# A change to a kernel

A Trainium2 kernel in raw Bass. Each change is traced through the code before it is run; then its result is given, and at the end why.

## The inputs

From the reference program:

~~~python
kernel_name = 'mk_adaln_ffn_d2_seqx_r8_ae1ce8'
~~~

The reference program's inputs, by name, type and shape:

~~~text
x: float32 [64, 32, 512]
cond_128: float32 [64, 128]
fside_S_0: float32 [32]
L0_cond_W0: float32 [128, 128]
L0_cond_b0: float32 [128]
L0_cond_W1: float32 [128, 128]
L0_cond_b1: float32 [128]
L0_cond_W2: float32 [128, 8]
L0_cond_b2: float32 [8]
L0_cond_weight: float32 [8, 32, 32, 1]
L0_cond_bias_k: float32 [8, 32]
L0_ffn_gate_q: int32 [1376, 512]
L0_ffn_gate_scale: float32 [1376]
L0_ffn_gate_A: float32 [512, 32]
L0_ffn_gate_B: float32 [32, 1376]
L0_ffn_up_q: int32 [1376, 512]
L0_ffn_up_scale: float32 [1376]
L0_ffn_up_A: float32 [512, 32]
L0_ffn_up_B: float32 [32, 1376]
L0_ffn_down_q: int32 [512, 1376]
L0_ffn_down_scale: float32 [512]
L0_ffn_down_A: float32 [1376, 32]
L0_ffn_down_B: float32 [32, 512]
L1_cond_weight: float32 [32, 8, 9]
L1_cond_c_weight: float32 [32, 128]
L1_ffn_weight: float32 [512, 512]
~~~

## The kernel

This version passes the check below. Parts that the changes do not touch are left out, as marked.

~~~python
from contextlib import ExitStack
from concourse import mybir
F32 = mybir.dt.float32
F32R = mybir.dt.float32r
BF16 = mybir.dt.bfloat16
I32 = mybir.dt.int32
ACT = mybir.ActivationFunctionType
ALU = mybir.AluOpType
AX_X = mybir.AxisListType.X
P = 128
B, S, H = 64, 32, 512
TOKENS = B * S
I = 1376
# ... lines 14 to 19 left out
HC = H // P
IC = -(-I // P)
GROUPS = TOKENS // P
GB = P // S
TILE = 512
TILES = TOKENS // TILE
# ... lines 26 to 32 stand in the diff
OUTS = 4
WARM = (4, 2, 1, 6, 1, 2)
LRC = R * I // P
# ... lines 36 to 45 stand in the diff
ROUND_SCALE, ROUND_MIN = 2.0 ** 20, 1.5 * 2.0 ** 14
COND_WIDTHS = (B, P, P, EXPERTS, 1, 1, EXPERTS)
COND_AT = tuple(sum(COND_WIDTHS[:n]) for n in range(len(COND_WIDTHS)))
COND_COLS = sum(COND_WIDTHS)
OB = P // S
def width(ic):
    return min(P, I - ic * P)
def build(nc, x, cond_pack, cond_w, bias_k, gate_q, up_q, gate_s, up_s,
          lr_a, lr_b, down_q, down_s, down_a, down_b, conv_w, ctx_w, fside, ffn_w,
          batch_mask, ident_in, sel_in, turned, bias_row, lr_b_rows, out):
    with ExitStack() as ctx:
        def sb(name, shape, dt, stack=ctx):
            return stack.enter_context(nc.sbuf_tensor(name, shape, dt))
        def sem(name):
# ... lines 60 to 69 stand in the diff
        y_buf = sb("y_buf", [P, 2, H], F32)
        small = sb("small", [P, 10], F32)
        amax = sb("amax", [P, WMAX + HC], F32)
        x1_hi = sb("x1_hi", [P, HC, TILE], F32R)
        x1_lo = sb("x1_lo", [P, HC, TILE], F32R)
        down_w = sb("down_w", [P, IC, H], F32R)
        lr_b4 = sb("lr_b4", [P, 2, I], F32R)
# ... lines 77 to 83 left out
        b_buf = sb("b_buf", [P, 2, TILE], F32)
# ... lines 85 to 95 left out
        early = ExitStack()
# ... lines 97 to 112 left out
        stage_ctx_w = sb("stage_ctx_w", [P, S], F32, early)
        used = 4 * (COND_COLS + 2 * B + 3 * EXPERTS + B + 6 + S + S // OB * P + TILE + HC * 2 * R + P
                    + GB + GROUPS + S + S)
        pad_h = sb("pad_h", [P, (4 * IC * TILE - used) // 4 + 32], F32, early)
        stage_lr_b = sb("stage_lr_b", [P, 2, LRC], F32, early)
        lr_b_parts = sb("lr_b_parts", [P, 2, 2, LRC], F32R, early)
        warm_ones = sb("warm_ones", [P, TILE], BF16, early)
# ... lines 120 to 146 stand in the diff
        w_m16 = agg_b[:, TOKENS // 2 + H // 2:TOKENS // 2 + H].bitcast(BF16)
        w_plus = agg_b[:, TOKENS // 2 + H:TOKENS // 2 + 2 * H]
# ... lines 149 to 151 left out
        x_in = [sem(f"x_in{t}") for t in range(TILES)]
# ... lines 153 to 157 left out
        conv_in = sem("conv_in")
# ... lines 159 to 171 left out
        mix_ready, mix_saved, mix_rest = sem("mix_ready"), sem("mix_saved"), sem("mix_rest")
# ... lines 173 to 176 left out
        q_ready = sem("q_ready")
        scale_ready = sem("scale_ready")
# ... lines 179 to 185 stand in the diff
        p_mm, p_hi_ready, p_lo_ready = sem("p_mm"), sem("p_hi_ready"), sem("p_lo_ready")
        sel_mm, t4_hi_ready, t4_lo_ready = sem("sel_mm"), sem("t4_hi_ready"), sem("t4_lo_ready")
        q_mm, l_mm = sem("q_mm"), sem("l_mm")
        ag_ready, au_ready = sem("ag_ready"), sem("au_ready")
        g_ready, u_ready = sem("g_ready"), sem("u_ready")
        silu_ready, h_ready = sem("silu_ready"), sem("h_ready")
        h_hi_ready, h_lo_ready = sem("h_hi_ready"), sem("h_lo_ready")
        down_mm = sem("down_mm")
        pd_mm, pd_hi_ready, pd_lo_ready = sem("pd_mm"), sem("pd_hi_ready"), sem("pd_lo_ready")
        seld_mm = sem("seld_mm")
# ... lines 196 to 206 stand in the diff
        x_scale_ready = sem("x_scale_ready")
        v_ready, m_ready = sem("v_ready"), sem("m_ready")
# ... lines 209 to 216 left out
        def slot_width(n):
            kind, ic = slots[n]
# ... lines 219 to 221 left out
        def slot_dram(n):
            kind, ic = slots[n]
            a = {"gate": gate_q, "up": up_q, "down": down_q}[kind]
            return a[:, H * ic:H * ic + slot_width(n)]
        def slot_weights(n):
            kind, ic = slots[n]
            w = {"gate": gate_w[:], "up": up_w[:], "down": down_w[:].rearrange("p c n -> p (c n)")}[kind]
            return w[:, H * ic:H * ic + slot_width(n)]
        def bank(ic, n):
            return 4 * (ic % 2) + n
        split_buf = [a_buf[:, 1, :], b_buf[:, 1, :], a_buf[:, 0, :], b_buf[:, 0, :]]
        pa = [h_hi[:, IC - 2, :], h_lo[:, IC - 2, :]]
        high_rows, low_rows = (slice(0, 64), slice(64, P)), (slice(64, P), slice(0, 64))
        t4 = [h_hi[:, IC - 1, :], h_lo[:, IC - 1, :]]
# ... lines 236 to 244 stand in the diff
            return sum(fused(e) == by_act for e in range(g))
        def wait_evicted(engine, g):
# ... lines 247 to 251 left out
            if n >= OUTS and g == steps[n][0]:
                engine.wait_ge(out_done[n % OUTS], 16 * (n // OUTS))
# ... lines 254 to 268 stand in the diff
        def _(sp):
            sp.dma_start(cond_in_sb[:], cond_pack).then_inc(cond_in, 16)
# ... lines 271 to 280 left out
            sp.dma_start(x_nat[:, 0:TG, :], x_tile(x, 0)).then_inc(x_in[0], 16)
# ... lines 282 to 287 left out
            sp.dma_start(lr_b_rows.rearrange("m v r (c n) -> (r c) m v n", n=LRC),
                         plain(lr_b_parts[:])).then_inc(lrb_stored, 16)
# ... lines 290 to 292 left out
            for half in range(2):
                sp.dma_start(plain(lr_b4[half * 2 * R:(half + 1) * 2 * R]),
                             lr_b_rows.rearrange("m v r n -> (v r) m n")).then_inc(lrb_laid, 16)
            for n in range(6, RING):
                load_slot(n)
            sp.dma_start(stage_sel[:], sel_in).then_inc(sel_w_in, 16)
# ... lines 299 to 305 stand in the diff
            for n in range(RING, 2 * IC):
                load_slot(n)
            sp.dma_start(x_nat[:, TG:2 * TG, :], x_tile(x, 1)).then_inc(x_in[1], 16)
            for n in range(2 * IC, 3 * IC):
                load_slot(n)
            sp.wait_ge(q_ready, 3 * IC)
# ... lines 312 to 320 stand in the diff
                    sp.wait_ge(q_mm, 2 * TILES * IC)
# ... lines 322 to 329 stand in the diff
                    sp.wait_ge(cond_mm, TILES * HC)
                    sp.dma_start(ffn_f, ffn_w).then_inc(ffn_in, 16)
                store(g)
            for g in range(XT):
                load(g)
            for j in range(TG):
                for g in range(CONV_FROM[j] + XT, min(CONV_FROM[j] + CONV_AFTER[j] + XT, GROUPS)):
                    if j == TG - 1 and g == GROUPS - 3:
                        store(GROUPS - 1)
                    load(g)
                if j < TG - 1:
                    store((TILES - 1) * TG + j)
            for n, (g, k) in enumerate(steps):
                for e in range(g, g + k):
                    wait_evicted(sp, e)
                sp.dma_start(out[g * P:(g + k) * P, :].rearrange("(k p) h -> p k h", p=P),
                             o_buf[:, n % OUTS, 0:k * H].rearrange("p (k h) -> p k h", k=k)
# ... lines 347 to 350 left out
        def _(pe):
            mm = nc.tensor.matmul
# ... lines 353 to 358 left out
            mm(ps[:, 0, 0:B], w0_sb, cond_sb, start=True, stop=True).then_inc(h0_mm, 1)
            keep_clock(WARM[1])
            pe.wait_ge(h0_act, 1)
            mm(ps[:, 1, 0:B], w1_sb, h0[:], start=True, stop=True).then_inc(h1_mm, 1)
            keep_clock(WARM[2])
            pe.wait_ge(h1_act, 1)
            mm(ps[0:B, 2, 0:EXPERTS], h1[:], w2_sb, start=True, stop=True).then_inc(logit_mm, 1)
# ... lines 366 to 371 left out
            for o in range(S // OB):
                last = mm(ps[:, MIX_BANK, o * B:(o + 1) * B], cond_w_sb[:, o, :], att_t[:], start=True, stop=True)
            last.then_inc(mix_mm, 1)
# ... lines 375 to 378 left out
            mm(ps[0:B, 2, 0:S], att_t[:], bias_k_sb[:], start=True, stop=True).then_inc(row_mm, 1)
            def condition(t):
                pe.wait_ge(x_in[t], 16)
                for c in range(HC):
                    to = FIRST_BANK[c] if t == 0 else c
                    if to == MIX_BANK:
                        pe.wait_ge(mix_saved, 1)
                    for g in range(t * TG, (t + 1) * TG):
                        last = mm(ps[:, to, (g % TG) * P:(g % TG + 1) * P], x_nat[:, g, c * P:(c + 1) * P],
                                  mix[:, g, :], start=True, stop=True)
                    last.then_inc(cond_mm, 1)
# ... lines 390 to 399 left out
            def down(t, j):
                if j == 0:
                    pe.wait_ge(u_ready, t * IC + IC - 1)
                    if t == 0:
                        pe.wait_ge(down_ready, 1)
                if j >= 2:
                    pe.wait_ge(y_ready, t * TG + j - 1)
                for ic in range(IC):
                    k = width(ic)
                    if j == 0:
                        pe.wait_ge(h_lo_ready, t * IC + ic + 1)
                        if t == 0:
                            pe.wait_ge(q_ready, 2 * IC + ic + 1)
# ... lines 413 to 416 left out
                    for part in (h_hi, h_lo):
# ... lines 418 to 421 left out
                        last = mm(ps[:, 4 + j % 2, :], part[0:k, ic, j * P:(j + 1) * P], down_w[0:k, ic, :],
# ... lines 423 to 425 left out
                last.then_inc(down_mm, 1)
                if j > 0:
                    down_low_rank(t, j)
            def quantised_chunk(t, ic, m, c):
# ... lines 430 to 433 left out
                for part in (x1_hi, x1_lo):
                    last = mm(ps[0:k, bank(ic, 2 * m), :], w[:, H * ic + c * k:H * ic + (c + 1) * k],
                              part[:, c, :], start=c == 0 and part is x1_hi, stop=c == HC - 1 and part is x1_lo)
                if c == HC - 1:
                    last.then_inc(q_mm, 1)
# ... lines 439 to 441 left out
            def low_rank(t, ic, m):
                mm(ps[0:width(ic), bank(ic, 2 * m + 1), :], lr_b4[:, m, ic * P:ic * P + width(ic)], t4[m],
                   start=True, stop=True).then_inc(l_mm, 1)
            def spread(diagonal, to, mm_sem):
                pe.wait_ge(diagonal, 1)
                mm(ps[:, to, 0:P], ones[:], diag[:], start=True, stop=True).then_inc(mm_sem, 1)
# ... lines 448 to 471 stand in the diff
            def context():
                pe.wait_ge(conv_in, 4 * 16)
                for m in range(2):
                    last = mm(ps[m * B:(m + 1) * B, 3, 0:S], cond_sb, stage_ctx_w[:], start=True, stop=True)
                last.then_inc(ctx_mm, 1)
            for t in range(TILES):
# ... lines 478 to 481 left out
                for c in range(HC):
                    pe.wait_ge(x1_hi_ready, t * HC + c + 1)
                    pe.wait_ge(x1_lo_ready, t * HC + c + 1)
                    for part in (x1_hi, x1_lo):
                        last = mm(ps[:, bank(0, 1), :], lr_a_w[:, c].rearrange("p m v r -> p (m v r)"),
                                  part[:, c, :], start=c == 0 and part is x1_hi,
                                  stop=c == HC - 1 and part is x1_lo)
                    if c == HC - 1:
                        last.then_inc(p_mm, 1)
# ... lines 491 to 502 left out
                if t > 0:
                    pe.wait_ge(y_ready, t * TG)
                for m in range(2):
                    mm(ps[:, bank(1, 2 * m + 1), :], sel[:], pa[m], start=True, stop=True).then_inc(sel_mm, 1)
# ... lines 507 to 520 left out
                for ic in range(2, IC):
                    for m in range(2):
                        pe.wait_ge((g_ready, u_ready)[m], t * IC + ic - 1)
# ... lines 524 to 530 left out
                for j in range(TG):
                    down(t, j)
                    if t + 1 < TILES and j == TG - 2:
                        if t == 0:
                            pe.wait_ge(mix_rest, OB * GB)
                        condition(t + 1)
                    if t == TILES - 1:
                        for n in range(CONV_AFTER[j]):
                            convolve(CONV_FROM[j] + n)
            spread(x_diag, 6, x_row_mm)
            pe.wait_ge(wq_step, W_STEPS * HC)
            def add_input(g):
                if g >= 8:
                    wait_evicted(pe, g - 8)
                mm(ps[:, g % 8, :], diag[:], x_nat[:, g, :], start=True, stop=False)
            pe.wait_ge(x_scale_ready, 6)
            pe.wait_ge(x2_ready, GROUPS)
            if fused(0):
                add_input(0)
            for n, (g0, k) in enumerate(steps):
                pe.wait_ge(q_fp8_ready, n + 1)
                for g in range(g0, g0 + k):
                    if not fused(g) and g >= 8:
                        wait_evicted(pe, g - 8)
                    for c in range(HC):
                        last = mm(ps[:, g % 8, :], by_chunk(q_fp8[:, n % 2], k)[:, c, (g - g0) * P:(g - g0 + 1) * P],
                                  ffn_q[:, c * H:(c + 1) * H], start=c == 0 and not fused(g), stop=c == HC - 1)
                    last.then_inc(ffn_mm, 1)
# ... lines 559 to 562 left out
        def _(act):
            copy, activation = ACT.Copy, nc.scalar.activation
# ... lines 565 to 578 left out
            activation(lr_a_w[:, :, :, 0, :], stage_lr_a[:], copy).then_inc(lra_hi, 1)
            act.wait_ge(lrb_in, 16)
            activation(lr_b_parts[:, :, 0, :], stage_lr_b[:], copy).then_inc(lrb_hi, 1)
            act.wait_ge(mix_mm, 1)
            act.wait_ge(mix_zero, 1)
            for q in range(2, OB):
                for b in range(GB):
                    last = activation(*mix_cells(ps[:, MIX_BANK, :], q, b, 0, TG), copy)
            last.then_inc(mix_ready, 1)
            def split_high(t, c):
                act.wait_ge(xs_ready, t * HC + c + 1)
                activation(x1_hi[:, c, :], split_buf[c], copy).then_inc(x1_hi_ready, 1)
            def split_mixed(t):
                for c in range(HC):
                    split_high(t, c)
            def x_a_high(t):
                act.wait_ge(p_mm, t + 1)
                for m, rows in enumerate(high_rows):
                    activation(pa[m][rows], ps[rows, bank(0, 1), :], copy, scale=LR_SCALE).then_inc(p_hi_ready, 1)
# ... lines 598 to 604 stand in the diff
            x_a_high(0)
# ... lines 606 to 612 stand in the diff
                activation(down_b4[:], stage_down_b[:], copy).then_inc(down_hi, 1)
            def repeated_high(t):
                for m in range(2):
                    act.wait_ge(sel_mm, 2 * t + m + 1)
# ... lines 617 to 623 stand in the diff
            def down_parts_high(t):
                act.wait_ge(pd_mm, t + 1)
                activation(pd[0:2 * R, :], ps[0:2 * R, 6, :], copy, scale=LR_SCALE).then_inc(pd_hi_ready, 1)
            def down_high(t):
                act.wait_ge(seld_mm, t + 1)
                activation(t4d[:], ps[:, 7, :], copy).then_inc(t4d_hi_ready, 1)
            def h_high(t, ic):
                n = t * IC + ic
# ... lines 632 to 650 stand in the diff
                else:
                    act.wait_ge(scale_ready, 2)
                for ic in range(IC):
                    n = t * IC + ic
                    k = width(ic)
                    act.wait_ge(q_mm, 2 * n + 1)
# ... lines 657 to 660 left out
                    act.wait_ge(q_mm, 2 * n + 2)
                    activation(b_buf[0:k, ic % 2, :], ps[0:k, bank(ic, 2), :], copy,
# ... lines 663 to 665 left out
                    if t == 0 and ic == 2:
# ... lines 667 to 674 stand in the diff
                    activation(a_buf[0:k, ic % 2, :], a_buf[0:k, ic % 2, :], ACT.Silu).then_inc(silu_ready, 1)
                    if t == 0 and 4 <= ic < 4 + OB:
                        spread_rest(ic - 4)
                    if t == TILES - 1 and W_SPREAD <= ic < W_SPREAD + HC:
# ... lines 679 to 683 left out
                        activation(w_abs16, ffn_f[:, c * H:(c + 1) * H], ACT.Abs,
                                   scale=w_round).then_inc(w_abs, 1)
                h_high(t, IC - 1)
                down_parts_high(t)
                for j in range(TG):
                    if j == 0 and t < TILES - 1:
# ... lines 690 to 707 stand in the diff
                activation(by_chunk(v16[:, n % 2], k), t_t[:, :, g * P:(g + k) * P], ACT.Abs,
                           scale=x_round).then_inc(v_ready, 1)
            def evict(n, g0, k):
                for g in range(g0, g0 + k):
                    wait_o_free(act, n, g)
                    if fused(g):
                        act.wait_ge(ffn_mm, g + 1)
                        activation(o_rows(n, g), ps[:, g % 8, :], copy, scale=out_scale).then_inc(o_act, 1)
# ... lines 716 to 725 left out
        def _(pool):
            nc.gpsimd.memset(mix[:], 0.0).then_inc(mix_zero, 1)
            pool.wait_ge(row_ready, 1)
            nc.gpsimd.dma_start(bias_row, row_sb).then_inc(row_stored, 16)
# ... lines 730 to 739 stand in the diff
                    k = width(ic)
# ... lines 741 to 755 stand in the diff
            v.memset(ones[:], 1.0).then_inc(const_set, 1)
# ... lines 757 to 759 left out
            v.tensor_tensor(logits[:], ps[0:B, 2, 0:EXPERTS], b2_sb, ALU.add).then_inc(soft, 1)
            dve.wait_ge(soft, 1)
            v.tensor_reduce(stat[:, 0:1], logits[:], AX_X, ALU.max, negate=True).then_inc(soft, 1)
# ... lines 763 to 775 left out
            v.tensor_tensor(lr_a_w[:, :, :, 1, :], stage_lr_a[:], plain(lr_a_w[:, :, :, 0, :]),
                            ALU.subtract).then_inc(lra_ready, 1)
            dve.wait_ge(lrb_hi, 1)
            v.tensor_tensor(lr_b_parts[:, :, 1, :], stage_lr_b[:], plain(lr_b_parts[:, :, 0, :]),
                            ALU.subtract).then_inc(lrb_ready, 1)
            dve.wait_ge(mix_mm, 1)
            dve.wait_ge(mix_zero, 1)
            for q in range(2):
                for b in range(GB):
                    last = v.tensor_copy(*mix_cells(ps[:, MIX_BANK, :], q, b, 0, TG))
            last.then_inc(mix_ready, 1)
            def convert(n):
                dve.wait_ge(q_in[n % RING], 16 * (n // RING + 1))
                v.tensor_scalar(slot_weights(n), slot(n), Q_ZERO, None, ALU.subtract).then_inc(q_ready, 1)
            def split_mixed(t):
                for c in range(HC):
                    dve.wait_ge(cond_mm, t * HC + c + 1)
                    v.tensor_tensor(split_buf[c], ps[:, FIRST_BANK[c] if t == 0 else c, :], agg_b[:, t * TILE:(t + 1) * TILE],
                                    ALU.add).then_inc(xs_ready, 1)
# ... lines 795 to 799 left out
            def split_low(t, c):
                dve.wait_ge(x1_hi_ready, t * HC + c + 1)
                v.tensor_tensor(x1_lo[:, c, :], split_buf[c], plain(x1_hi[:, c, :]),
                                ALU.subtract).then_inc(x1_lo_ready, 1)
            def x_a_low(t):
                for m in range(2):
                    dve.wait_ge(p_hi_ready, 2 * t + m + 1)
                    v.scalar_tensor_tensor(pa[m][low_rows[m]], ps[high_rows[m], bank(0, 1), :], LR_SCALE,
                                           plain(pa[m][high_rows[m]]), ALU.mult, ALU.subtract).then_inc(p_lo_ready, 1)
            dve.wait_ge(row_mm, 1)
            v.tensor_copy(row_sb, ps[0:B, 2, 0:S]).then_inc(row_ready, 1)
# ... lines 811 to 820 left out
            dve.wait_ge(conv_in, 4 * 16)
            dve.wait_ge(ctx_mm, 1)
            v.tensor_tensor(y_buf[:, 0, 0:S], ps[:, 3, 0:S], stage_side[:], ALU.add).then_inc(ctx_sum, 1)
            dve.wait_ge(ctx_sum, 1)
            v.tensor_tensor(y_buf[:, 1, 0:P].rearrange("p (b o) -> p b o", b=GB),
                            y_buf[:, 0, 0:S].unsqueeze(1).to_broadcast([P, GB, S]),
                            stage_mask[:, 0:GB].unsqueeze(2).to_broadcast([P, GB, S]), ALU.mult).then_inc(ctx_full, 1)
# ... lines 828 to 832 left out
            def down_b_low():
                dve.wait_ge(down_hi, 2)
                for q in (1, 3):
                    rows = slice(q * S, (q + 1) * S)
                    last = v.tensor_tensor(down_b4[rows, :], stage_down_b[rows, :], plain(down_b4[rows, :]),
# ... lines 838 to 846 stand in the diff
            def down_scaled(t, j):
                n = t * TG + j
                dve.wait_ge(down_mm, n + 1)
                if n >= 2:
                    dve.wait_ge(x2_ready, n - 1)
                v.tensor_tensor(y_buf[:, j % 2, :], ps[:, 4 + j % 2, :], down_sb[:], ALU.mult).then_inc(yq_ready, 1)
            def down_parts_low(t):
                dve.wait_ge(pd_hi_ready, t + 1)
                v.scalar_tensor_tensor(pd[2 * R:P, :], ps[0:2 * R, 6, :], LR_SCALE, plain(pd[0:2 * R, :]), ALU.mult,
                                       ALU.subtract).then_inc(pd_lo_ready, 1)
            def down_low(t):
                dve.wait_ge(t4d_hi_ready, t + 1)
                v.tensor_tensor(t4d[64:P, :], ps[64:P, 7, :], plain(t4d[64:P, :]), ALU.subtract).then_inc(
                    t4d_lo_ready, 1)
            def down_sum(t, j):
                n = t * TG + j
                dve.wait_ge(down_l_mm, n + 1)
                dve.wait_ge(yq_ready, n + 1)
                v.tensor_tensor(y_buf[:, j % 2, :], ps[:, 6 + j % 2, :], y_buf[:, j % 2, :],
                                ALU.add).then_inc(y_ready, 1)
            def diagonal(col, largest, done):
                dve.wait_ge(largest, 1)
                v.tensor_scalar(diag[:], ident[:], amax[:, col:col + 1], None, ALU.mult).then_inc(done, 1)
            def scale_from(row_mm, at, largest, inverse, steps_done):
                dve.wait_ge(row_mm, 1)
                v.tensor_reduce(largest, ps[:, at, 0:P], AX_X, ALU.max).then_inc(steps_done, 1)
# ... lines 873 to 881 left out
            def weight_largest():
                dve.wait_ge(wmax_part, HC)
                v.tensor_reduce(amax[:, XMAX + 1:XMAX + 2], amax[:, WMAX:WMAX + HC], AX_X, ALU.max).then_inc(wmax, 1)
# ... lines 885 to 891 left out
            def round_weight(n):
# ... lines 893 to 899 left out
                elif n % W_STEPS == 1:
                    v.scalar_tensor_tensor(w_plus, w, w_scale, w_m16, ALU.mult, ALU.add).then_inc(wq_step, 1)
                elif n % W_STEPS == 2:
                    v.tensor_tensor(w_m16, w_plus, w_m16, ALU.subtract).then_inc(wq_step, 1)
                else:
# ... lines 905 to 919 stand in the diff
                    x_a_low(t)
                for m in range(2):
                    dve.wait_ge(t4_hi_ready, 2 * t + m + 1)
                    v.tensor_tensor(t4[m][64:P], ps[64:P, bank(1, 2 * m + 1), :], plain(t4[m][64:P]),
                                    ALU.subtract).then_inc(t4_lo_ready, 1)
                for ic in range(IC):
# ... lines 926 to 939 left out
                    v.tensor_tensor(a, ps[0:k, bank(ic, 1), :], a, ALU.add).then_inc(g_ready, 1)
                    dve.wait_ge(au_ready, n + 1)
                    dve.wait_ge(l_mm, 2 * n + 2)
                    v.tensor_tensor(b, ps[0:k, bank(ic, 3), :], b, ALU.add).then_inc(u_ready, 1)
                    dve.wait_ge(silu_ready, n + 1)
                    dve.wait_ge(u_ready, n + 1)
                    v.tensor_tensor(a, a, b, ALU.mult).then_inc(h_ready, 1)
                    if t == TILES - 1:
# ... lines 948 to 954 left out
                        if ic >= W_SPREAD:
                            first = W_EACH * (ic - W_SPREAD)
                            for n in range(first, min(first + W_EACH, W_STEPS * HC)):
                                round_weight(n)
                if t == 0:
                    for later in range(EARLY + 2 * IC, 3 * IC):
                        convert(later)
                if t == TILES - 1:
# ... lines 963 to 969 stand in the diff
                    down_scaled(t, j)
                    if j == 0:
                        if t == 0:
                            dve.wait_ge(row_in, 16)
                        if t == TILES - 1:
                            for n in range(CONV_AFTER[0]):
# ... lines 976 to 978 left out
                    if j == 2 and t + 1 < TILES:
                        split_mixed(t + 1)
                    if t == TILES - 1 and 0 < j < TG - 1:
                        for n in range(CONV_AFTER[j]):
                            conv_sum(CONV_FROM[j] + n)
# ... lines 984 to 992 stand in the diff
            v.tensor_reduce(amax[:, XMAX:XMAX + 1], amax[:, 0:XMAX], AX_X, ALU.max).then_inc(xmax, 1)
            diagonal(XMAX, xmax, x_diag)
# ... lines 995 to 1012 left out
            def add_round(n, g, k):
                dve.wait_ge(m_ready, n + 1)
                v.scalar_tensor_tensor(by_chunk(v_plus[:, n % 2], k), t_t[:, :, g * P:(g + k) * P], x_scale,
                                       by_chunk(m16[:, n % 2], k), ALU.mult, ALU.add).then_inc(v_plus_ready, 1)
            def subtract(n, g, k):
# ... lines 1018 to 1020 left out
                v.tensor_tensor(q_fp8[:, n % 2, 0:k * H], v_plus[:, n % 2, 0:k * H], m16[:, n % 2, 0:k * H],
                                ALU.subtract).then_inc(q_fp8_ready, 1)
            def output(n, g0, k):
                for g in range(g0, g0 + k):
                    wait_o_free(dve, n, g)
                    if not fused(g):
                        dve.wait_ge(ffn_mm, g + 1)
                        v.scalar_tensor_tensor(o_rows(n, g), ps[:, g % 8, :], out_scale, x_nat[:, g, :],
                                               ALU.mult, ALU.add).then_inc(o_dve, 1)
# ... lines 1030 to 1039 left out
def kernel(x, cond_128, fside_S_0, L0_cond_W0, L0_cond_b0, L0_cond_W1, L0_cond_b1, L0_cond_W2, L0_cond_b2,
# ... lines 1041 to 1060 left out
    for at, w in zip(COND_AT, (a(cond_128).T, a(L0_cond_W0), a(L0_cond_W1), a(L0_cond_W2), a(L0_cond_b0)[:, None],
                               a(L0_cond_b1)[:, None], broadcast(L0_cond_b2, B))):
        cond_pack[:w.shape[0], at:at + w.shape[1]] = w
    w = a(L1_cond_weight)
    conv_w = np.zeros((S, PHASES, SHIFTS, PHASES, S), w.dtype)
# ... lines 1066 to 1077 left out
    arrays = {
# ... lines 1079 to 1088 left out
        "ffn_w": a(L1_ffn_weight)[order][:, order].reshape(HC, P, H).transpose(1, 0, 2).reshape(P, -1),
        "batch_mask": batch_mask, "ident": np.eye(P, dtype=np.float32), "sel": sel,
    }
    arrays = {f"in_{k}": np.ascontiguousarray(v) for k, v in arrays.items()}
    nc = bacc.Bacc("TRN2", target_bir_lowering=False, num_devices=1, dynamic_dma_scratch_size=1024)
# ... lines 1094 to 1100 stand in the diff
    r = run_bass_kernel_spmd(nc, [arrays], core_ids=[0])
    result = np.empty((TOKENS, H), np.float32)
    result[:, order] = r.results[0]["out"]
    return result.reshape(B, S, H)
~~~

## The check

Each version is built for the chip and then run in the instruction-level simulator with its race detector on. The run must end, and the outputs must be finite and agree with the reference within bounds. A version can fail by a data race, a semaphore race, a deadlock, NaN or inf, wrong values, a read of memory that it has not written, or a refusal by the build. The simulator fills memory that was never written with NaN and refuses most reads of bytes that still belong to an earlier tile.

## Change 1, to the kernel above

~~~diff
--- before.py
+++ after.py
@@ -26,7 +26,6 @@
 TG = TILE // P
 PHASES = H // P
 SHIFTS = 3
-Q = 2 * GB
 CG = S // CONV_GROUPS
 STEPS = (1,) + (2,) * (GROUPS // 2 - 1) + (1,)
 RING = 8
@@ -36,10 +35,11 @@
 MIX_BANK, BIAS_BANK = 5, 4
 FIRST_BANK = (6, 3, 7, MIX_BANK)
 EARLY = 6
-XT = 4
+XT = 8
+CONV_BANKS = 4
 CONV_AFTER = (3, 3, 2, 8)
 CONV_FROM = tuple(sum(CONV_AFTER[:j]) for j in range(TG))
-XMAX, WMAX = PHASES * GROUPS, PHASES * GROUPS + 2
+XMAX, WMAX = GROUPS, GROUPS + 2
 W_SPREAD = 5
 W_EACH = 3
 W_STEPS = 4
@@ -60,10 +60,10 @@
             return ctx.enter_context(nc.semaphore(name))
         ps = ctx.enter_context(nc.psum_tensor("ps", [P, 8, 512], F32))
         x_nat = sb("x_nat", [P, GROUPS, H], F32)
-        conv_wt = sb("conv_wt", [P, SHIFTS, 2, P], F32R)
+        conv_wt = sb("conv_wt", [P, SHIFTS, P], F32)
         ctx_rhs = sb("ctx_rhs", [P, GB, S], F32R)
         ctx_pick = sb("ctx_pick", [P, GROUPS], F32R)
-        stage = sb("stage", [P, 2, H], F32R)
+        mix_kept = sb("mix_kept", [P, H], F32)
         diag = sb("diag", [P, P], F32)
         ident = sb("ident", [P, P], F32)
         ones = sb("ones", [P, P], F32)
@@ -120,27 +120,28 @@
         pad_lr = sb("pad_lr", [P, 2 * I + H - 6 * LRC - TILE // 2], F32, early)
         stage_down_b = sb("stage_down_b", [P, H], F32, early)
         stage_down_a = sb("stage_down_a", [P, IC, R], F32, early)
-        stage_conv = sb("stage_conv", [P, SHIFTS, P], F32, early)
+        pad_conv = sb("pad_conv", [P, SHIFTS, P], F32, early)
         early.close()
         cond_sb, w0_sb, w1_sb, w2_sb, b0_sb, b1_sb, b2_sb = (
             cond_in_sb[0:rows, COND_AT[n]:COND_AT[n] + COND_WIDTHS[n]]
             for n, rows in enumerate((P, P, P, P, P, P, B)))
         phase2 = ExitStack()
         t_t = sb("t_t", [P, HC, TOKENS], F32, phase2)
-        xt_own = [sb(f"xt{n}", [P, Q, P + 2], F32R, phase2) for n in range(2)]
-        pad_2 = sb("pad_2", [P, 2 * HC * I - HC * TOKENS - 2 * Q * (P + 2)], F32, phase2)
+        xt_own = [sb(f"xt{n}", [P, GB, P + 2], F32, phase2) for n in range(4)]
+        pad_2 = sb("pad_2", [P, 2 * HC * I - HC * TOKENS - 4 * GB * (P + 2)], F32, phase2)
         v16 = sb("v16", [P, 2, 2 * H], BF16, phase2)
         m16 = sb("m16", [P, 2, 2 * H], BF16, phase2)
         v_plus = sb("v_plus", [P, 2, 2 * H], F32, phase2)
         q_fp8 = sb("q_fp8", [P, 2, 2 * H], BF16, phase2)
         o_buf = sb("o_buf", [P, OUTS, 2 * H], F32, phase2)
         phase2.close()
+        def plain(ap):
+            return ap.bitcast(F32)
         xt = [t[:] for t in xt_own] + [
-            t[:].rearrange("p c t -> p (c t)")[:, 0:Q * (P + 2)].rearrange("p (q n) -> p q n", q=Q)
-            for t in (x1_hi, x1_lo)]
+            plain(t[:]).rearrange("p c t -> p (c t)")[:, n * GB * (P + 2):(n + 1) * GB * (P + 2)].rearrange(
+                "p (b n) -> p b n", b=GB) for t in (x1_hi, x1_lo) for n in range(2)]
         w_max, w_inv, x_max, x_inv, w_scale, w_round, x_scale, x_round, out_scale, out_inv = (
             small[:, n:n + 1] for n in range(10))
-        conv_part = b_buf
         ffn_f = mix[:].rearrange("p g q -> p (g q)")
         ffn_q = agg_b[:, 0:TOKENS // 2].bitcast(BF16)
         w_abs16 = agg_b[:, TOKENS // 2:TOKENS // 2 + H // 2].bitcast(BF16)
@@ -179,7 +180,6 @@
         lra_hi, lra_ready = sem("lra_hi"), sem("lra_ready")
         lrb_hi, lrb_ready = sem("lrb_hi"), sem("lrb_ready")
         down_hi, down_ready = sem("down_hi"), sem("down_ready")
-        conv_hi, conv_ready = sem("conv_hi"), sem("conv_ready")
         cond_mm = sem("cond_mm")
         xs_ready = sem("xs_ready")
         x1_hi_ready, x1_lo_ready = sem("x1_hi_ready"), sem("x1_lo_ready")
@@ -196,11 +196,10 @@
         t4d_hi_ready, t4d_lo_ready = sem("t4d_hi_ready"), sem("t4d_lo_ready")
         down_l_mm = sem("down_l_mm")
         yq_ready, y_ready, x2_ready = sem("yq_ready"), sem("y_ready"), sem("x2_ready")
-        stage_hi_ready, stage_lo_ready = sem("stage_hi_ready"), sem("stage_lo_ready")
         stored = sem("stored")
         xt_in = [sem(f"xt_in{n}") for n in range(XT)]
         xt_zero = sem("xt_zero")
-        conv_mm, part_out, z_ready = sem("conv_mm"), sem("part_out"), sem("z_ready")
+        conv_mm, z_ready = sem("conv_mm"), sem("z_ready")
         amax_ready = sem("amax_ready")
         wmax, w_diag, w_row_mm, w_steps = sem("wmax"), sem("w_diag"), sem("w_row_mm"), sem("w_steps")
         xmax, x_diag, x_row_mm, x_steps = sem("xmax"), sem("x_diag"), sem("x_row_mm"), sem("x_steps")
@@ -236,9 +235,6 @@
         steps = [(sum(STEPS[:n]), k) for n, k in enumerate(STEPS)]
         def by_chunk(ap, k):
             return ap[:, 0:k * H].rearrange("p (c q) -> p c q", c=HC)
-        def conv_out(g, part):
-            banks = ps[:, 2 * (g % 2):2 * (g % 2) + 2, :].rearrange("p k (b m n) -> p (k b) m n", b=2, m=2)
-            return banks[:, :, part, :]
         def fused(g):
             return g % 4 != 3
         def evicted_before(g, by_act):
@@ -254,15 +250,12 @@
         def o_rows(n, g):
             j = g - steps[n][0]
             return o_buf[:, n % OUTS, j * H:(j + 1) * H]
-        def plain(ap):
-            return ap.bitcast(F32)
         def x_tile(dram, t):
             return dram[t * TILE:(t + 1) * TILE, :].rearrange("(g p) h -> p g h", p=P)
         def mix_cells(src, q, b, g0, g1):
             cells = src[q * S:(q + 1) * S, :].rearrange("p (o g b) -> p b g o", g=GROUPS, b=GB)[:, b, g0:g1]
             blocks = mix[b * S:(b + 1) * S, g0:g1, b * S:(b + 1) * S].rearrange("p g (o q) -> p q g o", q=OB)[:, q]
             return blocks, cells
-        mix_kept = plain(stage[:, 0, :])
         row_sb = y_buf[0:B, 1, P:P + S]
         block = ctx.enter_context(nc.Block())
         @block.sync
@@ -299,7 +292,7 @@
             sp.dma_start(down_sb[:], down_s).then_inc(down_in, 16)
             sp.dma_start(stage_down_a[:].rearrange("p c r -> p (c r)"), down_a).then_inc(down_in, 16)
             sp.dma_start(stage_down_b[:], down_b).then_inc(down_in, 16)
-            sp.dma_start(stage_conv[:].rearrange("p s n -> p (s n)"), conv_w).then_inc(conv_in, 16)
+            sp.dma_start(conv_wt[:].rearrange("p s n -> p (s n)"), conv_w).then_inc(conv_in, 16)
             sp.dma_start(stage_mask[:], batch_mask).then_inc(conv_in, 16)
             sp.dma_start(stage_side[:], fside).then_inc(conv_in, 16)
             sp.dma_start(stage_ctx_w[:], ctx_w).then_inc(conv_in, 16)
@@ -312,9 +305,8 @@
             for t in range(2, TILES):
                 sp.dma_start(x_nat[:, t * TG:(t + 1) * TG, :], x_tile(x, t)).then_inc(x_in[t], 16)
             def store(g):
-                sp.wait_ge(stage_hi_ready, g + 1)
-                sp.wait_ge(stage_lo_ready, g + 1)
-                sp.dma_start(turned[g].rearrange("m p h -> p m h"), plain(stage[:])).then_inc(stored, 16)
+                sp.wait_ge(x2_ready, g + 1)
+                sp.dma_start(turned[g], x_nat[:, g, :]).then_inc(stored, 16)
             def load(g):
                 sp.wait_ge(stored, 16 * (g + 1))
                 if g < XT:
@@ -322,8 +314,8 @@
                     sp.wait_ge(xt_zero, XT)
                 else:
                     sp.wait_ge(conv_mm, g - XT + 1)
-                sp.dma_start(plain(xt[g % XT][:, :, 1:P + 1]),
-                             turned[g].rearrange("m (b c) (k n) -> (c k) (m b) n", b=GB, n=P)
+                sp.dma_start(xt[g % XT][:, :, 1:P + 1],
+                             turned[g].rearrange("(b c) (k n) -> (c k) b n", b=GB, n=P)
                              ).then_inc(xt_in[g % XT], 16)
             for g in range((TILES - 1) * TG):
                 if g == (TILES - 1) * TG - 1:
@@ -448,24 +440,20 @@
             def convolve(g):
                 pe.wait_ge(xt_in[g % XT], 16 * (g // XT + 1))
                 if g == 0:
-                    pe.wait_ge(conv_ready, 1)
+                    pe.wait_ge(conv_in, 4 * 16)
                     pe.wait_ge(ctx_ready, 2)
                     pe.wait_ge(u_ready, TILES * IC)
-                if g >= 2:
-                    pe.wait_ge(z_ready, g - 1)
+                if g >= CONV_BANKS:
+                    pe.wait_ge(z_ready, g - CONV_BANKS + 1)
+                    pe.wait_ge(amax_ready, g - CONV_BANKS + 1)
+                to = ps[:, g % CONV_BANKS, :]
                 for b in range(GB):
-                    bank_out = ps[:, 2 * (g % 2) + b // 2, :].rearrange("p (b n) -> p b n", b=2)
                     for k in range(SHIFTS):
-                        for m in range(2):
-                            mm(bank_out[:, b % 2, :], xt[g % XT][:, m * GB + b, k:k + P],
-                               conv_wt[:, k].rearrange("p m n -> p (m n)"),
-                               start=b % 2 == 0 and k == 0 and m == 0, stop=False)
-                    if b % 2 == 1:
-                        last = mm(bank_out[:, :, 0:P].rearrange("p b (f o) -> p b f o", f=PHASES),
-                                  ctx_pick[:, g:g + 1].to_broadcast([P, P]),
-                                  ctx_rhs[:, b - 1:b + 1].unsqueeze(2).to_broadcast([P, 2, PHASES, S]),
-                                  start=False, stop=True)
-                last.then_inc(conv_mm, 1)
+                        mm(to[:, b * P:(b + 1) * P], xt[g % XT][:, b, k:k + P], conv_wt[:, k],
+                           start=b == 0 and k == 0, stop=False)
+                mm(to.rearrange("p (b f o) -> p b f o", b=GB, f=PHASES), ctx_pick[:, g:g + 1].to_broadcast([P, P]),
+                   ctx_rhs[:].unsqueeze(2).to_broadcast([P, GB, PHASES, S]),
+                   start=False, stop=True).then_inc(conv_mm, 1)
             keep_clock(WARM[5])
             pe.wait_ge(mix_ready, 2)
             condition(0)
@@ -598,7 +586,7 @@
             act.wait_ge(aggb_mm, 1)
             activation(agg_b[:, 0:TILE], ps[:, BIAS_BANK, :], copy).then_inc(aggb_ready, 1)
             act.wait_ge(mix_ready, 2)
-            activation(mix_kept, ps[:, MIX_BANK, :], copy).then_inc(mix_saved, 1)
+            activation(mix_kept[:], ps[:, MIX_BANK, :], copy).then_inc(mix_saved, 1)
             split_mixed(0)
             act.wait_ge(sel_w_in, 16)
             activation(sel[:], stage_sel[:], copy)
@@ -606,7 +594,7 @@
             def spread_rest(q):
                 act.wait_ge(mix_saved, 1)
                 for b in range(GB):
-                    activation(*mix_cells(mix_kept, q, b, TG, GROUPS), copy).then_inc(mix_rest, 1)
+                    activation(*mix_cells(mix_kept[:], q, b, TG, GROUPS), copy).then_inc(mix_rest, 1)
             def down_weights_high():
                 act.wait_ge(down_in, 3 * 16)
                 activation(down_a_w[:, :, 0, :], stage_down_a[:], copy).then_inc(down_hi, 1)
@@ -617,7 +605,6 @@
                     activation(t4[m], ps[:, bank(1, 2 * m + 1), :], copy).then_inc(t4_hi_ready, 1)
             def convolution_high():
                 act.wait_ge(conv_in, 4 * 16)
-                activation(conv_wt[:, :, 0, :], stage_conv[:], copy).then_inc(conv_hi, 1)
                 activation(ctx_pick[:], stage_mask[:, GB:], copy).then_inc(ctx_ready, 1)
                 act.wait_ge(ctx_full, 1)
                 activation(ctx_rhs[:].rearrange("p b o -> p (b o)"), y_buf[:, 1, 0:P], copy).then_inc(ctx_hi, 1)
@@ -632,19 +619,13 @@
                 act.wait_ge(h_ready, n + 1)
                 k = width(ic)
                 activation(h_hi[0:k, ic, :], a_buf[0:k, ic % 2, :], copy).then_inc(h_hi_ready, 1)
-            def stage_high(g):
-                act.wait_ge(x2_ready, g + 1)
-                if g > 0:
-                    act.wait_ge(stored, 16 * g)
-                activation(stage[:, 0, :], x_nat[:, g, :], copy).then_inc(stage_hi_ready, 1)
-            def conv_low(g):
+            def conv_evict(g):
                 act.wait_ge(conv_mm, g + 1)
                 if g == 0:
-                    act.wait_ge(h_ready, TILES * IC)
-                if g >= 2:
-                    act.wait_ge(z_ready, g - 1)
-                activation(conv_part[:, g % 2, :].rearrange("p (b n) -> p b n", b=GB), conv_out(g, 1),
-                           copy).then_inc(part_out, 1)
+                    act.wait_ge(q_mm, 2 * TILES * IC)
+                activation(t_t[:, :, g * P:(g + 1) * P].rearrange("p f (b o) -> p b f o", b=GB),
+                           ps[:, g % CONV_BANKS, :].rearrange("p (b f o) -> p b f o", b=GB, f=PHASES),
+                           copy).then_inc(z_ready, 1)
             for t in range(TILES):
                 if t > 0:
                     x_a_high(t)
@@ -667,8 +648,6 @@
                         down_weights_high()
                     if ic >= 1:
                         h_high(t, ic - 1)
-                    if ic == 3 and t > 0:
-                        stage_high(t * TG - 1)
                     if ic == 3 and t == 0:
                         convolution_high()
                     act.wait_ge(g_ready, n + 1)
@@ -690,18 +669,15 @@
                         down_high(t)
                     if j == 2 and t < TILES - 1:
                         split_mixed(t + 1)
-                    if j < TG - 1 and t < TILES - 1:
-                        stage_high(t * TG + j)
                     if t == TILES - 1:
                         first, end = CONV_FROM[j], CONV_FROM[j] + CONV_AFTER[j]
                         before = (CONV_AFTER[0], 1, 1, 0)[j]
                         for g in range(first, first + before):
-                            conv_low(g)
+                            conv_evict(g)
                         if j == 0:
                             down_high(t)
-                        stage_high(t * TG + j)
                         for g in range(first + before, end):
-                            conv_low(g)
+                            conv_evict(g)
             def magnitude(n, g, k):
                 if n >= 2:
                     act.wait_ge(m_ready, n - 1)
@@ -730,10 +706,6 @@
             pool.wait_ge(row_stored, 16)
             nc.gpsimd.dma_start(agg_b[:, TILE:], bias_row.rearrange("b o -> (b o)")[TILE:].partition_broadcast(P)
                                 ).then_inc(row_in, 16)
-            def stage_low(g):
-                pool.wait_ge(stage_hi_ready, g + 1)
-                nc.gpsimd.tensor_tensor(stage[:, 1, :], x_nat[:, g, :], plain(stage[:, 0, :]),
-                                        ALU.subtract).then_inc(stage_lo_ready, 1)
             for t in range(TILES):
                 for ic in range(IC):
                     n = t * IC + ic
@@ -741,15 +713,11 @@
                     pool.wait_ge(h_hi_ready, n + 1)
                     nc.gpsimd.tensor_tensor(h_lo[0:k, ic, :], a_buf[0:k, ic % 2, :], plain(h_hi[0:k, ic, :]),
                                             ALU.subtract).then_inc(h_lo_ready, 1)
-                    if ic == 3 and t > 0:
-                        stage_low(t * TG - 1)
                 for j in range(TG if t + 1 < TILES else TG - 1):
                     n = t * TG + j
                     pool.wait_ge(y_ready, n + 1)
                     nc.gpsimd.tensor_tensor(x_nat[:, n, :], y_buf[:, j % 2, :], x_nat[:, n, :],
                                             ALU.add).then_inc(x2_ready, 1)
-                    if j < TG - 1:
-                        stage_low(n)
         @block.vector
         def _(dve):
             v = nc.vector
@@ -838,9 +806,6 @@
                                            ALU.subtract)
                 last.then_inc(down_ready, 1)
             def convolution_low():
-                dve.wait_ge(conv_hi, 1)
-                v.tensor_tensor(conv_wt[:, :, 1, :], stage_conv[:], plain(conv_wt[:, :, 0, :]),
-                                ALU.subtract).then_inc(conv_ready, 1)
                 dve.wait_ge(ctx_hi, 1)
                 low = ctx_rhs[B:P].rearrange("p b o -> p (b o)")
                 v.tensor_tensor(low, y_buf[B:P, 1, 0:P], plain(low), ALU.subtract).then_inc(ctx_ready, 1)
@@ -905,15 +870,9 @@
                     v.tensor_scalar(ffn_q[:, c * H:(c + 1) * H], w_m16, FP8_MAX, -FP8_MAX, ALU.min,
                                     ALU.max).then_inc(wq_step, 1)
             def conv_sum(g):
-                dve.wait_ge(part_out, g + 1)
-                if g == 0:
-                    dve.wait_ge(q_mm, 2 * TILES * IC)
-                v.tensor_tensor(t_t[:, :, g * P:(g + 1) * P].rearrange("p f (b o) -> p b f o", b=GB),
-                                conv_out(g, 0).rearrange("p b (f o) -> p b f o", f=PHASES),
-                                conv_part[:, g % 2, :].rearrange("p (b f o) -> p b f o", b=GB, f=PHASES),
-                                ALU.add).then_inc(z_ready, 1)
+                dve.wait_ge(conv_mm, g + 1)
                 dve.wait_ge(z_ready, g + 1)
-                v.tensor_reduce(amax[:, PHASES * g:PHASES * (g + 1)], t_t[:, :, g * P:(g + 1) * P], AX_X, ALU.max,
+                v.tensor_reduce(amax[:, g:g + 1], ps[:, g % CONV_BANKS, :], AX_X, ALU.max,
                                 apply_absolute_value=True).then_inc(amax_ready, 1)
             for t in range(TILES):
                 if t > 0:
@@ -963,7 +922,7 @@
                     dve.wait_ge(q_mm, 2 * TILES * IC)
                     for n in range(XT):
                         for at in (0, P + 1):
-                            last = v.memset(plain(xt[n][:, :, at:at + 1]), 0.0)
+                            last = v.memset(xt[n][:, :, at:at + 1], 0.0)
                         last.then_inc(xt_zero, 1)
                 down_parts_low(t)
                 for j in range(TG):
@@ -984,9 +943,6 @@
             n = GROUPS - 1
             dve.wait_ge(y_ready, n + 1)
             v.tensor_tensor(x_nat[:, n, :], y_buf[:, n % 2, :], x_nat[:, n, :], ALU.add).then_inc(x2_ready, 1)
-            dve.wait_ge(stage_hi_ready, n + 1)
-            v.tensor_tensor(stage[:, 1, :], x_nat[:, n, :], plain(stage[:, 0, :]),
-                            ALU.subtract).then_inc(stage_lo_ready, 1)
             for g in range(CONV_FROM[-1], GROUPS):
                 conv_sum(g)
             dve.wait_ge(amax_ready, GROUPS)
@@ -1094,7 +1050,7 @@
     aps = [nc.dram_tensor(k, v.shape, mybir.dt.from_np(v.dtype), kind="ExternalInput").ap()
            for k, v in arrays.items()]
     out = nc.dram_tensor("out", (TOKENS, H), F32, kind="ExternalOutput").ap()
-    turned = nc.dram_tensor("turned", (GROUPS, 2, P, H), F32, kind="Internal").ap()
+    turned = nc.dram_tensor("turned", (GROUPS, P, H), F32, kind="Internal").ap()
     bias_row = nc.dram_tensor("bias_row", (B, S), F32, kind="Internal").ap()
     lr_b_rows = nc.dram_tensor("lr_b_rows", (2, 2, R, I), F32, kind="Internal").ap()
     build(nc, *aps, turned, bias_row, lr_b_rows, out)
~~~

### Trace

1. The hunks, in diff order.
 - Constants: `Q` is removed, `XT` goes from 4 to 8, `CONV_BANKS = 4` is added, and `XMAX, WMAX` become 16 and 18 (they were 64 and 66).
 - Allocation: `conv_wt` becomes F32 [P, 3, 128]; `stage` is replaced by `mix_kept` [P, 512].
 - Views: `stage_conv` becomes `pad_conv`. `xt_own` becomes four [P, 4, 130] F32 tensors, and four more slots are views of `x1_hi` and `x1_lo`. `plain` moves up; `conv_part` goes.
 - Semaphores: `conv_hi`, `conv_ready`, `stage_hi_ready`, `stage_lo_ready` and `part_out` go.
 - Sync queue: `conv_w` lands directly in `conv_wt`; `store` reads `x_nat`; `load` reads the reshaped `turned`.
 - PE: `convolve` uses fp32 operands and one bank per group, `g % 4`.
 - ACT: `stage_high` goes; `conv_low` becomes `conv_evict`, which writes `t_t` and increments `z_ready`.
 - Pool: `stage_low` goes.
 - Vector: the low half of `conv_wt` and the last `stage` write go; `conv_sum` now only reduces from PSUM.
 - DRAM: `turned` becomes (16, 128, 512).

2. Sizes. TOKENS = 2048, GROUPS = 16, TG = 4, TILES = 4, GB = 4, HC = 4, IC = 11. Two old `xt` tensors hold 2 * 8 * 130 = 2080 words; four new ones hold 4 * 4 * 130 = 2080. `pad_2` is unchanged, while `conv_wt`, `stage`/`mix_kept` and `amax` shrink, so space is no concern. A view in `x1_hi` ends at word 2 * 520 = 1040 of 2048, inside the tensor.

3. Do the new `xt` slots 4..7 collide with readers of `x1_hi`? The memsets follow `dve.wait_ge(q_mm, 2 * TILES * IC)`, which is 88, the last quantised matmul. The loads wait for `xt_zero` at XT = 8, and the memset loop increments it 8 times. The borders are written by memset and columns 1..128 by the load, so nothing is read unwritten.

4. `load` shape: `"(b c) (k n) -> (c k) b n"` gives c = 32 and k = 4, so dim 0 is 128 rows at stride 128, then b = 4 and n = 128. The destination `[:, :, 1:P + 1]` is [128, 4, 128]. These agree.

5. `convolve` in PSUM. Group g uses bank g % 4, and `start=b == 0 and k == 0` clears that bank's bits once. Columns of b = 1..3 then find clear bits and overwrite, which is the first idiom the Trainium skill gives under PSUM for groups sharing a bank. The context matmul covers 4 * 4 * 32 = 512 columns, exactly one bank. Banks 0..3 were last used by ic = 10, and `u_ready` at 44 closes their reads. `down` uses banks 4..7.

6. Do ACT and Vector meet in one bank? `conv_evict(g)` reads after `conv_mm` g + 1; `conv_sum(g)` waits for `z_ready` g + 1 before its reduce. PE at g = 4 waits for `z_ready` 1 and `amax_ready` 1. One bank never has two users. The reduce fills `amax[:, g]` for g = 0..15, and `amax[:, 0:XMAX]` reads exactly those 16 columns.

7. `conv_wt` is written by the DMA on `conv_in`, and PE waits for `4 * 16` at g = 0, the full total. `mix_kept` is written before `mix_saved`, for which `spread_rest` waits.

8. Removed waits around `stored`. Formerly `stage_high(g)` waited for `stored` 16 * g, so store g could not be issued before store g - 1 had landed. Now `store(g)` waits only for `x2_ready` g + 1 and reads `x_nat[:, g, :]`. Stores 0..11 are issued without any of them waiting for another, all on `stored`. `load(0)` then waits for 16 while any of those twelve may supply increments. The Trainium skill's DMA page warns of exactly this: two DMAs in flight on one semaphore can meet a wait early, and completion is not FIFO per issuing engine. This is a possible fault; whether it bites depends on the timing and on how strict the detector is.

9. Does the unchanged load/store schedule on the sync queue still fit XT = 8? The lines are `for g in range(CONV_FROM[j] + XT, min(CONV_FROM[j] + CONV_AFTER[j] + XT, GROUPS))`, then `if j < TG - 1: store((TILES - 1) * TG + j)`. CONV_FROM = (0, 3, 6, 8). Before the j loop, stores 0..11 and loads 0..7 are issued. `load(7)` needs `stored` 128, available from 12 stores (192).
 - j = 0: loads 8, 9, 10 need `stored` up to 176 and `conv_mm` 1, 2, 3. PE runs `convolve(0..2)` after `down(3, 0)`, so these pass. Then `store(12)`.
 - j = 1: range(11, 14) is loads 11, 12, 13. `load(11)` needs 192 and `conv_mm` 4; `load(12)` needs 208, which store 12 supplies. `load(13)` needs `stored` 16 * 14 = 224.

10. Who supplies increments 209..224? Only `store` increments `stored`, 16 each. Before `load(13)` the queue has issued stores 0..12, thirteen of them, for 208 in all. `store(13)` stands after the inner loop of j = 1, behind `load(13)` on the same in-order sync stream. The wait for 224 therefore blocks the instruction that would satisfy it. With XT = 4, j = 1 gave loads 7, 8, 9 and the wait was 160, which explains why the earlier version ran.

11. The later trips confirm the mismatch. j = 2 gives range(14, 16), loads 14 and 15, before `store(14)`. j = 3 gives range(16, 16), empty, so `if j == TG - 1 and g == GROUPS - 3: store(GROUPS - 1)` never runs and `store(15)` does not exist. `load(15)` would need 256 from at most 15 stores, 240. Both are unsatisfiable.

12. What follows the block: PE stops at `convolve(13)` on `xt_in[5]` reaching 32, ACT at `conv_evict(13)` on `conv_mm` 14, Vector at `z_ready` 14. The output stores sit behind `load(13)` on the sync queue. No other engine can release it.

13. Weighing. The stop at `load(13)` holds on every schedule and follows from printed lines and constants alone. The shared `stored` semaphore is a possible race met earlier in program order and the chief rival for the label. The arithmetic, PSUM and space checks closed. The forecast is a hang, with a semaphore race second.

Verdict before the run: it deadlocks (chance of passing: 2 in 100).

### Result

The version failed with a semaphore race.

~~~text
SemaphoreRace: SP (I-165) waits for semaphore $192 stored >= 16, which can be met by SP (I-138) (incremented it to 16) and also by SP (I-162) (incremented it to 192): on hardware the wait may pass after either.
~~~

## Trying a fix

Step 8 found this fault: `load(0)` waits for `stored` at 16 (SP I-165), and store 0 (I-138) or store 11 (I-162, 12 * 16 = 192) can supply it. Each store must wait for the previous one. The blocked `load(13)` of steps 9 to 11, and `x2_ready` 15 in `store(14)`, need mending too.

~~~diff
--- before.py
+++ after.py
@@ -307,4 +307,6 @@
             def store(g):
                 sp.wait_ge(x2_ready, g + 1)
+                if g > 0:
+                    sp.wait_ge(stored, 16 * g)
                 sp.dma_start(turned[g], x_nat[:, g, :]).then_inc(stored, 16)
             def load(g):
@@ -325,11 +327,8 @@
             for g in range(XT):
                 load(g)
-            for j in range(TG):
-                for g in range(CONV_FROM[j] + XT, min(CONV_FROM[j] + CONV_AFTER[j] + XT, GROUPS)):
-                    if j == TG - 1 and g == GROUPS - 3:
-                        store(GROUPS - 1)
-                    load(g)
-                if j < TG - 1:
-                    store((TILES - 1) * TG + j)
+            for g in range(XT, GROUPS):
+                if g >= (TILES - 1) * TG:
+                    store(g)
+                load(g)
             for n, (g, k) in enumerate(steps):
                 for e in range(g, g + k):
@@ -943,4 +942,5 @@
             n = GROUPS - 1
             dve.wait_ge(y_ready, n + 1)
+            dve.wait_ge(x2_ready, n)
             v.tensor_tensor(x_nat[:, n, :], y_buf[:, n % 2, :], x_nat[:, n, :], ALU.add).then_inc(x2_ready, 1)
             for g in range(CONV_FROM[-1], GROUPS):
~~~

Store g now waits for 16 * g, so every uncounted increment follows the counted ones. Stores 12 to 15 each precede their own load, and `load(15)` gets its 256. The wait for `x2_ready` 15 puts Vector's sixteenth increment after Pool's fifteenth, which the removed `stage_high(14)` used to secure. No wait closes a cycle in the printed order. The risk left is a second ordering that the removed staging supplied in left-out lines, or the accuracy bound. Chance of passing: 82 in 100.

The patched version passed the check.

The pass confirms that the patched version has neither the race nor the hang; it was not run on a chip. The patch cures the fault but gives up overlap between stores, and store 12 now follows `load(11)`. "Each store must wait for the previous one" is too strong: loads that wait for the total of the stores in flight, or separate semaphores, would do. The `x2_ready` hunk was not tested alone, so its need is not proven.

## Why change 1 failed

By the Trainium skill's DMA page, a count shared by DMAs in flight does not tell which one landed. A DMA's increment that a wait does not count is safe only if ordered after the wait or after the counted increments.

In the passing kernel, `stage_high(g)` had `act.wait_ge(stored, 16 * g)` before it rewrote `stage`, and `store(g)` needed its result, so each store landed before the next was issued.

The hang needs its own rule: on an in-order queue, a wait must be satisfiable by what was issued before it or by other engines.

By that page a chip may be harmed by the race too: a load could read `turned` before its store has landed. The later `q_mm` wait makes this unlikely for load 0, but orders no store (not run).

The trace in hindsight. Step 8 found the real cause, but left it at "whether it bites depends on the timing and on how strict the detector is". Step 13 then ranked the hang above it, although it noted that the race is met earlier in program order. The check's own list names a semaphore race as a failure, and twelve unordered stores against a wait for 16 are one.

The arithmetic of steps 9 to 11 recounts correctly: `load(13)` needs 224 and thirteen stores give 208. No run showed that hang, since the race was reported first.

Step 12 is wrong on Vector: `conv_sum(13)` meets `dve.wait_ge(conv_mm, g + 1)` first, so it would stop at `conv_mm` 14, not `z_ready`.

The trace also missed `x2_ready`. Pool makes the fifteenth increment and Vector the sixteenth, and in the failing version the printed lines order Vector's neither after Pool's nor after the wait of `store(14)` for 15. No run reported it.

To carry over. When a change removes a staging buffer, check whether its reuse wait was what kept DMAs on a shared semaphore one at a time. If it was, a wait that counts only some of their increments is a race unless each increment it does not count is ordered after the wait or after the counted ones; rank that race ahead of a hang further down the queue. Check likewise every other semaphore that the removed steps waited on, above all one that two engines increment.
